# A change to a kernel

A Trainium2 kernel in raw Bass for eight cores. Each change is traced through the code before it is run; then its result is given, and at the end why.

## The inputs

From the reference program:

~~~python
kernel_name = 'mk_decoder_preln_d1_seqx_r4_9e0da5'
~~~

The reference program's inputs, by name, type and shape, before any split over the cores:

~~~text
x: float32 [32, 128, 256]
ctx_1024: float32 [32, 128, 256]
L0_attn_time_decay: float32 [256]
L0_attn_time_first: float32 [256]
L0_attn_time_mix_k: float32 [1, 1, 256]
L0_attn_time_mix_v: float32 [1, 1, 256]
L0_attn_time_mix_r: float32 [1, 1, 256]
L0_attn_W_key: float32 [256, 256]
L0_attn_W_value: float32 [256, 256]
L0_attn_W_receptance: float32 [256, 256]
L0_attn_W_output: float32 [256, 256]
L0_xattn_Wi: float32 [256, 256]
L0_xattn_bi: float32 [256]
L0_xattn_Wg: float32 [256, 256]
L0_xattn_bg: float32 [256]
L0_xattn_A: float32 [256, 256]
L0_xattn_Bm: float32 [256, 256]
L0_xattn_Wo: float32 [256, 256]
L0_xattn_bo: float32 [256]
L0_xattn_decay: float32 [1, 16, 1]
L0_ffn_w_gate: float32 [1024, 256]
L0_ffn_w_up: float32 [1024, 256]
L0_ffn_w_down: float32 [256, 1024]
~~~

## The kernel

This version passes the check below. Parts that the changes do not touch are left out, as marked.

~~~python
from collections import namedtuple
from contextlib import ExitStack
import concourse.bass as bass
from concourse import mybir
F32 = mybir.dt.float32
F16 = mybir.dt.float16
BF16 = mybir.dt.bfloat16
ALU = mybir.AluOpType
ACT = mybir.ActivationFunctionType
AX = mybir.AxisListType
CORES = 8
BATCH, T, D = 32, 128, 256
B = BATCH // CORES
INNER = 1024
P = 128
H = D // P
# ... lines 17 to 31 left out
TOKMAX = SMAX * B
Chunk = namedtuple("Chunk", "c p steps n first end seg set")
def make_chunks():
    out, t, seen = [], 0, {}
    for c, s in enumerate(STEPS):
        k = seen.get(s, 0)
        seen[s] = k + 1
        out.append(Chunk(c, c % 2, s, s * B, t, t + s, s + 1, (s, k % 2)))
        t += s
    return out
CHUNKS = make_chunks()
FIRST, SECOND, LAST = CHUNKS[0], CHUNKS[1], CHUNKS[-1]
SETS = sorted({s.set for s in CHUNKS})
# ... lines 45 to 58 left out
RING_STEPS = sorted([fill_step(j) for j in range(RING_READY, GROUPS)] + [keep_step(j) for j in range(GROUPS)]
                    + [s.end for s in CHUNKS[:-1]])
def ring_done(g):
    return 1 + RING_READY + sum(at <= g for at in RING_STEPS)
COLS = ["decay_rate", "first", "mix_k", "mix_v", "mix_r", "bi", "bg", "retain"]
def wait(eng, sem, value):
    if value > 0:
        eng.wait_ge(sem, value)
def run(step, start, pre, post, late, once, end):
    for piece, *part in start:
        piece(*part)
    for g in range(T):
        if step is not None:
            step(CHUNKS[[s.end > g for s in CHUNKS].index(True)], g)
# ... lines 73 to 75 left out
        for s in CHUNKS[:-1]:
            for at, piece, *part in (late if s.c == NCH - 2 else post):
                if s.end + at == g:
                    piece(s, *part)
        for s in CHUNKS[1:]:
# ... lines 81 to 83 left out
    for piece, *part in end:
# ... lines 85 to 93 left out
def decoder_layer(nc, x_d, ctx_d, cols_d, wk_d, wv_d, wr_d, wo_d, wi_d, wg_d, a_d, bm_d, wx_d,
                  bo_d, gate_d, up_d, down_d, out_d):
    with ExitStack() as ctx:
        def sb(name, shape, dt=F32):
            return ctx.enter_context(nc.sbuf_tensor(name, shape, dt))
        def sem(name):
            return ctx.enter_context(nc.semaphore(name))
        def sems(*names):
            return [sem(n) for n in names]
# ... lines 103 to 107 left out
        ps_a = bank("ps_a")
        ps_x = bank("ps_x")
        ps_f = bank("ps_f")
        ps_gu = pair(bank, "ps_gu")
        ps_ring = bank("ps_ring")
        cols = sb("cols", [P, len(COLS), H])
        wk, wv, wr, wo, wi, wg, wx = (sb(n, [P, H, D]) for n in ("wk", "wv", "wr", "wo", "wi", "wg", "wx"))
        w_now, w_before = ([sb(f"{n}{i}", [P, H, D]) for i in range(3)] for n in ("w_now", "w_before"))
        unmix = sb("unmix", [P, 3, H])
# ... lines 117 to 130 left out
        def seg_tile(name, s):
            return sb(f"{name}_{s[0]}_{s[1]}", [P, H, B, s[0] + 1])
        def step_tile(name, s):
            return sb(f"{name}_{s[0]}_{s[1]}", [P, H, B, s[0]])
        dec_seg = {n: sb(f"dec_seg{n}", [P, H, B, n + 1]) for n in sorted(set(STEPS))}
        kseg, vseg, oseg, aseg, bseg, bvseg, pseg, qseg = (
            {s: seg_tile(n, s) for s in SETS}
            for n in ("kseg", "vseg", "oseg", "aseg", "bseg", "bvseg", "pseg", "qseg"))
        taur1 = step_tile("taur1", FIRST.set)
        dif = [{s: step_tile(f"dif{i}", s) for s in SETS} for i in range(3)]
        taur, ratio, fp, fq, den, rec, num, numg = (
            {s: step_tile(n, s) for s in SETS} for n in ("taur", "ratio", "fp", "fq", "den", "rec", "num", "numg"))
        cin = sb("cin", [P, H, B, T])
        ret_dec = {n: sb(f"ret_dec{n}", [P, H, B, n + 1]) for n in sorted(set(STEPS))}
        cseg, rseg = ({s: seg_tile(n, s) for s in SETS} for n in ("cseg", "rseg"))
        xin = sb("xin", [P, NCH, D])
        x2bo = sb("x2bo", [P, NCH, D])
        xn1, x2, xn2, x3, xc3, ot = (pair(sb, n, [P, D]) for n in ("xn1", "x2", "xn2", "x3", "xc3", "ot"))
# ... lines 149 to 154 stand in the diff
        xqm, xqT = pair(sb, "xqm", [P, D], F16), pair(sb, "xqT", [P, H, P], BF16)
        am3, amc, ramc, qs, sgh, hsc = (pair(sb, n, [P, 1]) for n in ("am3", "amc", "ramc", "qs", "sgh", "hsc"))
        th = pair(sb, "th", [P, UW])
        eg = pair(sb, "eg", [P, UW])
        idle = sb("idle", [P, 1])
        eg_last = sb("eg_last", [P, UNITS, UW])
        hid, hqm = sb("hid", [P, INNER]), sb("hqm", [P, INNER], F16)
        amh, amax, rmax, qh = (sb(n, [P, w]) for n, w in (("amh", UNITS), ("amax", 1), ("rmax", 1), ("qh", 1)))
        hmax, dq = pair(sb, "hmax", [P, 1]), pair(sb, "dq", [P, 1])
        hqT = sb("hqT", [P, NK, P], BF16)
        ld_x = [sem(f"ld_x{c}") for c in range(NCH)]
        ld_small, ld_ctx, ld_bo = sems("ld_small", "ld_ctx", "ld_bo")
        stored = [sem(f"stored{c}") for c in range(NCH)]
        ld_w = {n: sem(f"ld_{n}") for n in ("wk", "wv", "wr", "wo", "wi", "wg", "a", "bm", "wx")}
        ld_ffn = sems("ld_gate", "ld_up", "ld_down")
        zeroed, s_const, s_ident16, s_exp_w, s_cols, s_wdec, s_seg = sems(
            "zeroed", "s_const", "s_ident16", "s_exp_w", "s_cols", "s_wdec", "s_seg")
        s_warm, s_retdec = sem("s_warm"), sem("s_retdec")
        s_sgh, s_hsc, s_dq = sems("s_sgh", "s_hsc", "s_dq")
        s_ab, s_prep, s_ahi, s_alo = sems("s_ab", "s_prep", "s_ahi", "s_alo")
        s_wsum, s_wtot, s_wmean, s_wscale, s_wround, s_wclip, s_wq = sems(
            "s_wsum", "s_wtot", "s_wmean", "s_wscale", "s_wround", "s_wclip", "s_wq")
# ... lines 177 to 182 stand in the diff
        s_dif = sems("s_dif_decay", "s_dif_key", "s_dif_bonus")
        s_kvr = sems("s_k", "s_v", "s_r")
        s_o, s_exp, s_q, s_p, s_bv, carried_o = sems("s_o", "s_exp", "s_q", "s_p", "s_bv", "carried_o")
        carried_q, carried_p, carried_r = sems("carried_q", "carried_p", "carried_r")
        s_fq, s_den, s_rec, s_fp, s_num, s_numg, s_y = sems("s_fq", "s_den", "s_rec", "s_fp", "s_num", "s_numg", "s_y")
        pe_att, s_x2, s_x2bo, pe_xn2T = sems("pe_att", "s_x2", "s_x2bo", "pe_xn2T")
        s_csq, s_retr, s_ret, pe_inp, s_inp, pe_gate, s_tau, s_ginp = sems(
            "s_csq", "s_retr", "s_ret", "pe_inp", "s_inp", "pe_gate", "s_tau", "s_ginp")
        s_hi, s_lo, pe_rec, s_state = sems("s_hi", "s_lo", "pe_rec", "s_state")
        s_ring = sem("s_ring")
        s_taur1, s_silu = sems("s_taur1", "s_silu")
        pe_wx, s_x3, s_am3, s_amc, s_ramc, s_qs, s_xqm, pe_xqT, s_xqT = sems(
            "pe_wx", "s_x3", "s_am3", "s_amc", "s_ramc", "s_qs", "s_xqm", "pe_xqT", "s_xqT")
        pe_gu, s_th, s_eg, s_h, s_amh, s_amax, s_hmax, s_rmax, s_qh = sems(
            "pe_gu", "s_th", "s_eg", "s_h", "s_amh", "s_amax", "s_hmax", "s_rmax", "s_qh")
        pe_hqT, pe_dn, s_out = sems("pe_hqT", "pe_dn", "s_out")
        HALVES = 2
        s_hq, s_hqT = ([sem(f"{n}{q}") for q in range(HALVES)] for n in ("s_hq", "s_hqT"))
        REC_PARTS = [0, 1, 2, 5, 8]
        def hb(t):
            return t.rearrange("p h b t -> p (h b) t")
        def flat(t):
            return t[:].rearrange("p h b t -> p (h b t)")
        def by_tb(t):
            return t.rearrange("p h b t -> p h t b")
        def tokens(t, s):
            return t[:, :, 0:s.n].rearrange("p h (t b) -> p h t b", b=B)
        def halves(ps, s):
            return ps[:, 0:H * s.n].rearrange("p (h n) -> p h n", h=H)
        def kvr_bank(s, i):
            return (ps_a, ps_f, ps_gu[0])[i] if s.c == 0 else ps_a
        def triples(first, n):
            a = first % RING * B * H * 3
            return ps_ring[:, a:a + n * B * H * 3].rearrange("p (b h i) -> p b h i", h=H, i=3)
        def spare_bank(g):
            return ps_rec[1 - CHUNKS[[s.end > g for s in CHUNKS].index(True)].p]
        def hidden_bank(s, u):
            return (*ps_gu, ps_a, ps_x)[u] if s is LAST else ps_gu[u % 2]
        def as_hbt(ps, s):
            return ps[:, 0:H * s.n].rearrange("p (h t b) -> p h b t", h=H, t=s.steps)
        def recs(chunks):
            return (len(REC_PARTS) - 1) * (chunks - 1) + 1 if chunks else 0
        def difference(eng, s, m):
            wait(eng, s_o, s.c + 1)
            before, now = hb(oseg[s.set][:, :, :, 0:s.steps]), hb(oseg[s.set][:, :, :, 1:s.seg])
            k = hb(kseg[s.set][:, :, :, 1:s.seg])
            a, b = ((before, now), (k, now), (before, k))[m]
            eng.tensor_tensor(hb(dif[m][s.set][:]), a, b, ALU.subtract).then_inc(s_dif[m], 1)
        def numerator(eng, s):
# ... lines 232 to 237 stand in the diff
            eng.tensor_tensor(tokens(yT[s.p], s), by_tb(numg[s.set][:]), by_tb(rec[s.set][:]),
                               ALU.mult).then_inc(s_y, 1)
        def normalise(eng, s, k, src, dst):
            n = s.n
            wait(eng, s_rs[k], s.c + 1)
            eng.tensor_scalar(dst, src, mv[k][s.p][0:n, 0:1], rs[k][s.p][0:n, 0:1], ALU.subtract, ALU.mult)\
                .then_inc(s_xn[k], 1)
        def norm1(eng, s):
            normalise(eng, s, 0, xin[0:s.n, s.c, :], xn1[s.p][0:s.n])
        def norm2(eng, s):
            normalise(eng, s, 1, x2[s.p][0:s.n], xn2[s.p][0:s.n])
        def gated_inp(eng, s):
            wait(eng, s_tau, s.c + 1)
            w = slice(0, s.n)
            eng.tensor_tensor(ginp[s.p][:, :, w], tau[s.p][:, :, w], inp[s.p][:, :, w], ALU.mult).then_inc(s_ginp, 1)
        def centre3(eng, s):
            wait(eng, s_mv[2], s.c + 1)
            eng.tensor_scalar(xc3[s.p][0:s.n], x3[s.p][0:s.n], mv[2][s.p][0:s.n, 0:1], None, ALU.subtract)\
                .then_inc(s_xn[2], 1)
        block = ctx.enter_context(nc.Block())
        @block.sync
        def _(sp):
            def load_x(s):
                sp.dma_start(xin[0:s.n, s.c, :], x_d[s.first * B:s.end * B]).then_inc(ld_x[s.c], 16)
            def weight(name, t, src):
# ... lines 263 to 272 stand in the diff
            weight("bm", ab, bm_d)
            sp.dma_start(bo[:], bo_d).then_inc(ld_bo, 16)
            weight("wi", wi, wi_d)
            weight("wg", wg, wg_d)
            for m, src in enumerate((gate_d, up_d, down_d)):
                sp.dma_start(w_in[:, m, :], src).then_inc(ld_ffn[m], 16)
            weight("wx", wx, wx_d)
            for s in CHUNKS[2:]:
                load_x(s)
            for s in CHUNKS:
                sp.wait_ge(s_out, s.c + 1)
                sp.dma_start(out_d[s.first * B:s.end * B], ot[s.p][0:s.n, :]).then_inc(stored[s.c], 16)
            for s in CHUNKS:
                sp.wait_ge(stored[s.c], 16)
        @block.gpsimd
        def _(pool):
# ... lines 289 to 294 left out
            pool.memset(xnT[:, :, 0:B], 0.0)
            first = CHUNKS[0].set
            pool.memset(kseg[first][:, :, :, 0:1], NEG)
            pool.memset(bseg[first][:, :, :, 0:1], 0.0)
            pool.memset(bvseg[first][:, :, :, 0:1], 0.0)
# ... lines 300 to 308 left out
            pool.tensor_scalar(ident16[:], ident[:], 1.0, 0.0, ALU.mult, ALU.add).then_inc(s_ident16, 1)
            def on_pool(piece):
                return lambda s, *part: piece(pool, s, *part)
            def denominator(s):
                wait(pool, s_fq, s.c + 1)
                pool.tensor_scalar(hb(den[s.set][:]), hb(fq[s.set][:]), 2.0, 2.0, ALU.mult, ALU.add).then_inc(s_den, 1)
            def rstd(s, k):
                n = s.n
                wait(pool, s_mv[k], s.c + 1)
                pool.tensor_tensor(ve[k][s.p][0:n], mv[k][s.p][0:n, 1:2], eps[0:n], ALU.add).then_inc(s_ve[k], 1)
                wait(pool, s_ve[k], s.c + 1)
                pool.tensor_tensor(rs[k][s.p][0:n], ve[k][s.p][0:n], nhalf[0:n], ALU.pow).then_inc(s_rs[k], 1)
            def gate_scales(s):
# ... lines 322 to 325 left out
                pool.tensor_scalar(sgh[p][0:n], amc[p][0:n], w_127[0:n, 0:1], 2.0 if s is LAST else 1.0, ALU.mult,
                                   ALU.mult).then_inc(s_sgh, 1)
                wait(pool, s_sgh, s.c + 1)
                pool.tensor_scalar(hsc[p][0:n], amc[p][0:n], w_127[0:n, 1:2],
                                   1.0 if s is LAST else sgh[p][0:n, 0:1], ALU.mult, ALU.mult).then_inc(s_hsc, 1)
# ... lines 331 to 336 left out
            def mix_weights_r(now):
                if now:
                    pool.wait_ge(ld_small, 16)
                    pool.wait_ge(ld_w["wr"], 16)
                else:
                    pool.wait_ge(s_unmix, 1)
                dst, done = (w_now[2], s_w_now[2]) if now else (w_before[2], s_w_before[2])
                for h in range(H):
                    share = cols[:, 4, h:h + 1] if now else unmix[:, 2, h:h + 1]
                    last = pool.tensor_scalar(dst[:, h], wr[:, h], share, 0.0, ALU.mult, ALU.add)
                last.then_inc(done, 1)
            def carry(s, t_from, t_to, ready, done):
                if s.c + 1 == NCH:
                    return
                wait(pool, ready, s.c + 1)
                pool.tensor_copy(hb(t_to[CHUNKS[s.c + 1].set][:, :, :, 0:1]),
                                 hb(t_from[s.set][:, :, :, s.steps:s.seg])).then_inc(done, 1)
# ... lines 354 to 361 stand in the diff
                pool.tensor_tensor(hb(numg[s.set][:]), hb(taur1[:]), hb(num[s.set][:]), ALU.mult).then_inc(s_numg, 1)
            def residual_bias(s):
                if s.c == 0:
                    pool.wait_ge(ld_bo, 16)
                wait(pool, s_x2, s.c + 1)
                pool.tensor_tensor(x2bo[0:s.n, s.c], x2[s.p][0:s.n], bo[0:s.n], ALU.add).then_inc(s_x2bo, 1)
            def ternary(m, j):
                pool.wait_ge(s_wclip, WPIECES * m + j + 1)
                w = slice(j * WP, (j + 1) * WP)
# ... lines 371 to 377 stand in the diff
            ], pre=[
                (-49, rstd, 0), (-30, on_pool(difference), 0), (-29, on_pool(difference), 1),
                (-28, on_pool(difference), 2), (-25, weigh), (-25, denominator), (-21, on_pool(numerator)),
                (-18, on_pool(quotient)), (-13, rstd, 1), (-5, carry, pseg, bvseg, s_p, carried_p), (-4, residual_bias),
                (-3, carry, qseg, bseg, s_q, carried_q), (-3, carry, oseg, kseg, s_o, carried_o),
                (-3, carry, rseg, cseg, s_retr, carried_r),
                (-3, on_pool(gated_inp)),
            ], post=[(5, on_pool(centre3)), (6, rstd, 2), (9, gate_scales), (32, down_scale)],
                late=[(5, on_pool(centre3)), (6, rstd, 2), (9, gate_scales), (26, down_scale)],
                once=[(4, residual_bias, FIRST)]
                + weight_pieces(ternary, TERNARY_AT),
# ... lines 389 to 394 stand in the diff
            def step(s, g):
                k = g - s.first
                wait(act, pe_rec, g + 1)
                if g == 0 or g in RING_STEPS:
                    act.wait_ge(s_ring, ring_done(g))
                if g == T - 1:
                    state = states[s.p][:, :, k * B:(k + 1) * B]
                else:
                    state = triples(g + 1, 1)[:, :, :, 2].rearrange("p b h -> p h b")
                act.activation(state, halves(ps_rec[s.p], s)[:, :, k * B:(k + 1) * B], ACT.Tanh,
                               scale=1.0 / PRE_SCALE).then_inc(s_state, 1)
            def mix_weights_now(i):
                act.wait_ge(ld_w[("wk", "wv")[i]], 16)
                for h in range(H):
                    last = act.activation(w_now[i][:, h], (wk, wv)[i][:, h], ACT.Copy, scale=cols[:, 2 + i, h:h + 1])
                last.then_inc(s_w_now[i], 1)
            def denominator(s):
                wait(act, s_fq, s.c + 1)
                act.activation(den[s.set][:], fq[s.set][:], ACT.Copy, scale=2.0, bias=2.0).then_inc(s_den, 1)
            def square_ctx(s):
                if s.c == 0:
                    act.wait_ge(ld_ctx, 16)
                act.activation(hb(cseg[s.set][:, :, :, 1:s.seg]), hb(cin[:, :, :, s.first:s.end]), ACT.Square)\
# ... lines 418 to 423 stand in the diff
                wait(act, pe_kvr[0], s.c + 1)
                act.activation(kseg[s.set][:, :, :, 1:s.seg], as_hbt(kvr_bank(s, 0), s), ACT.Copy).then_inc(s_kvr[0], 1)
            def evac_v(s):
                wait(act, pe_kvr[1], s.c + 1)
                act.activation(vseg[s.set][:, :, :, 1:s.seg], as_hbt(kvr_bank(s, 1), s), ACT.Copy).then_inc(s_kvr[1], 1)
            def evac_r(s):
                wait(act, pe_kvr[2], s.c + 1)
                act.activation(taur[s.set][:], as_hbt(kvr_bank(s, 2), s), ACT.Tanh, scale=0.5).then_inc(s_kvr[2], 1)
            def one_more(s):
                wait(act, s_kvr[2], s.c + 1)
                act.activation(taur1[:], taur[s.set][:], ACT.Copy, bias=1.0).then_inc(s_taur1, 1)
            def exp_decay(s):
# ... lines 436 to 438 left out
                for h in range(H):
                    last = act.activation(aseg[s.set][:, h, :, 1:s.seg], dif[0][s.set][:, h], ACT.Exp,
                                          bias=wdec[:, h:h + 1])
                last.then_inc(s_exp, 1)
            def exp_key(s):
                wait(act, s_dif[1], s.c + 1)
                act.activation(hb(bseg[s.set][:, :, :, 1:s.seg]), hb(dif[1][s.set][:]), ACT.Exp).then_inc(s_exp, 1)
            def exp_bonus(s):
                wait(act, s_dif[2], s.c + 1)
                for h in range(H):
                    last = act.activation(ratio[s.set][:, h], dif[2][s.set][:, h], ACT.Exp, bias=nfirst[:, h:h + 1])
                last.then_inc(s_exp, 1)
            def evac_inp(s):
                wait(act, pe_inp, s.c + 1)
                for h in range(H):
                    last = act.activation(inp[s.p][:, h, 0:s.n], halves(ps_x, s)[:, h], ACT.Identity,
                                          bias=cols[:, 5, h:h + 1])
                last.then_inc(s_inp, 1)
            def evac_gate(s):
                wait(act, pe_gate, s.c + 1)
                for h in range(H):
                    last = act.activation(tau[s.p][:, h, 0:s.n], halves(ps_x, s)[:, h], ACT.Tanh,
# ... lines 461 to 477 left out
            def evac_xq(s):
                wait(act, pe_xqT, s.c + 1)
                act.activation(xqT[s.p][:, :, 0:s.n], halves(ps_f, s), ACT.Identity, bias=nmagic16[:, 0:1])\
# ... lines 481 to 498 left out
                wait(act, pe_hqT, HALVES * (s.c - 1) + q + 1)
                w = slice(q * INNER // HALVES, (q + 1) * INNER // HALVES)
                act.activation(hqm[0:s.n, w], hid[0:s.n, w], ACT.Identity, scale=qh[0:s.n, 0:1],
                               bias=magic16[0:s.n, 0:1]).then_inc(s_hq[q], 1)
            def evac_hq(s, q):
                k = NK // HALVES
                wait(act, pe_hqT, HALVES * s.c + q + 1)
                wait(act, pe_dn, s.c)
                act.activation(hqT[:, k * q:k * (q + 1), 0:s.n],
# ... lines 508 to 515 stand in the diff
            ], pre=[
                (-47, evac_norm), (-33, evac_k), (-20, square_ctx), (-29, exp_decay), (-28, exp_key), (-27, exp_bonus), (-26, evac_v),
                (-21, evac_r), (-7, evac_inp), (-4, evac_gate),
            ], post=[
                (9, quantise_x), (11, evac_xq), (14, silu_tanh, 0), (15, silu_tanh, 1), (19, silu_tanh, 2),
                (26, silu_tanh, 3),
                (32, quantise_h, 0), (33, quantise_h, 1), (34, evac_hq, 0), (39, evac_hq, 1),
            ], late=[
                (9, quantise_x), (11, evac_xq), (14, silu_tanh, 0), (15, silu_tanh, 1), (19, silu_tanh, 2),
                (20, silu_tanh, 3), (26, quantise_h, 0), (27, quantise_h, 1), (28, evac_hq, 0), (29, evac_hq, 1),
            ], once=weight_pieces(weight_sum, SUM_AT, SUM_SCALAR) + weight_pieces(round_weights, ROUND_AT), end=[
# ... lines 527 to 529 left out
        def _(dve):
# ... lines 531 to 540 left out
            def step(s, g):
# ... lines 542 to 545 left out
                dve.scalar_tensor_tensor(out=gs_hi[q][:, :, :, 2],
                                         in0=tau[s.p][:, :, k * B:(k + 1) * B].rearrange("p h b -> p b h"), scalar=1.0,
                                         in1=triples(g, 1)[:, :, :, 2], op0=ALU.add, op1=ALU.mult).then_inc(s_hi, 1)
# ... lines 549 to 553 left out
            def fill(j):
                g = GROUP * j
                s = CHUNKS[[s.end > g for s in CHUNKS].index(True)]
                k = (g - s.first) * B
# ... lines 558 to 560 left out
                dve.tensor_scalar(triples(g, GROUP)[:, :, :, 1].rearrange("p b h -> p h b"),
                                  tau[s.p][:, :, k:k + GROUP * B], 1.0, None, ALU.add).then_inc(s_ring, 1)
            def keep(first, last):
                s = CHUNKS[[s.end >= first for s in CHUNKS].index(True)]
                n = last - first + 1
                k = (first - 1 - s.first) * B
                dve.tensor_copy(states[s.p][:, :, k:k + n * B],
                                triples(first, n)[:, :, :, 2].rearrange("p b h -> p h b")).then_inc(s_ring, 1)
            def keep_group(j):
                g = GROUP * j
                keep(g + (g in [0] + [s.end for s in CHUNKS]), g + GROUP - 1)
            def constants():
# ... lines 573 to 575 left out
                dve.tensor_scalar(nfirst[:], cols[:, 1, :], -1.0, None, ALU.mult)
                dve.tensor_scalar(bgh[:], cols[:, 6, :], 0.5, None, ALU.mult)
                dve.tensor_scalar(wdec[:], wdec[:], -1.0, None, ALU.mult).then_inc(s_wdec, 1)
                dve.wait_ge(s_wdec, 1)
                for n in dec_seg:
                    for h in range(H):
                        dve.tensor_scalar(dec_seg[n][:, h, :, 1:], dec_seg[n][:, h, :, 1:], wdec[:, h:h + 1], None,
                                          ALU.add)
                    last = dve.memset(dec_seg[n][:, :, :, 0:1], NEG)
                last.then_inc(s_seg, 1)
            def retention_decay():
                dve.wait_ge(s_retdec, len(ret_dec))
                for n in ret_dec:
                    for h in range(H):
                        last = dve.tensor_scalar(ret_dec[n][:, h, :, 1:], ret_dec[n][:, h, :, 1:], cols[:, 7, h:h + 1],
                                                 None, ALU.add)
                last.then_inc(s_seg, 1)
            def retention(s):
# ... lines 594 to 597 left out
                dve.tensor_tensor_scan(flat(rseg[s.set]), flat(ret_dec[s.steps]), flat(cseg[s.set]), 0.0,
                                       ALU.mult, ALU.add).then_inc(s_retr, 1)
            def recurrence_weights(part):
                if part == 0:
                    dve.wait_ge(ld_w["a"], 16)
                    dve.wait_ge(ld_w["bm"], 16)
                    dve.scalar_tensor_tensor(out=ab[:], in0=a32[:], scalar=0.5, in1=ab[:], op0=ALU.mult, op1=ALU.add)\
# ... lines 605 to 616 left out
            def weight_sum(m, j):
                dve.wait_ge(ld_ffn[m], 16)
                dve.tensor_reduce(w_sum[:, m, j:j + 1], w_in[:, m, j * WP:(j + 1) * WP], AX.X, ALU.add,
                                  apply_absolute_value=True).then_inc(s_wsum_vector, 1)
            def weight_totals(m0, m1):
                dve.wait_ge(s_wsum, len([m for m, _ in SUM_START + SUM_SCALAR if m < m1]))
                dve.wait_ge(s_wsum_vector, len([m for m, _ in SUM_VECTOR if m < m1]))
                dve.tensor_reduce(w_tot[:, m0:m1], w_sum[:, m0:m1, :], AX.X, ALU.add).then_inc(s_wpart, 1)
            def weight_scales(m0, m1):
                k = 1 if m0 == 0 else 2
                dve.wait_ge(s_wtot, k)
                dve.tensor_scalar(w_mean[:, m0:m1], ps_gu[0][:, m0:m1], 1.0 / (INNER * D), Q_MIN, ALU.mult, ALU.max)\
# ... lines 629 to 638 left out
            def stats(s, k, src):
                n = s.n
                dve.bn_stats(st[k][s.p][0:n], src).then_inc(s_st[k], 1)
                wait(dve, s_st[k], s.c + 1)
                dve.bn_aggr(mv[k][s.p][0:n], st[k][s.p][0:n]).then_inc(s_mv[k], 1)
            def on_dve(piece):
                return lambda s: piece(dve, s)
            def stats1(s):
                wait(dve, ld_x[s.c], 16)
                stats(s, 0, xin[0:s.n, s.c, :])
# ... lines 649 to 654 stand in the diff
                for h in range(H):
                    last = dve.tensor_scalar(w_before[i][:, h], (wk, wv)[i][:, h], unmix[:, i, h:h + 1], None, ALU.mult)
                last.then_inc(s_w_before[i], 1)
            def scan_max(s):
                if s.c == 0:
                    dve.wait_ge(s_seg, 3)
                wait(dve, s_kvr[0], s.c + 1)
                wait(dve, carried_o, s.c)
                dve.tensor_tensor_scan(flat(oseg[s.set]), flat(dec_seg[s.steps]), flat(kseg[s.set]), 0.0,
                                       ALU.add, ALU.max).then_inc(s_o, 1)
            def scan_q(s):
                wait(dve, s_exp, 3 * s.c + 2)
                wait(dve, carried_q, s.c)
                dve.tensor_tensor_scan(flat(qseg[s.set]), flat(aseg[s.set]), flat(bseg[s.set]), 0.0,
                                       ALU.mult, ALU.add).then_inc(s_q, 1)
            def scan_p(s):
                wait(dve, s_bv, s.c + 1)
                wait(dve, carried_p, s.c)
                dve.tensor_tensor_scan(flat(pseg[s.set]), flat(aseg[s.set]), flat(bvseg[s.set]), 0.0,
                                       ALU.mult, ALU.add).then_inc(s_p, 1)
            def bonus_q(s):
                wait(dve, s_exp, 3 * s.c + 3)
                wait(dve, s_q, s.c + 1)
                dve.scalar_tensor_tensor(out=hb(fq[s.set][:]), in0=hb(ratio[s.set][:]), scalar=RATIO_MAX,
                                         in1=hb(qseg[s.set][:, :, :, 0:s.steps]), op0=ALU.min, op1=ALU.mult)\
                    .then_inc(s_fq, 1)
            def bonus_p(s):
                wait(dve, s_p, s.c + 1)
                dve.scalar_tensor_tensor(out=hb(fp[s.set][:]), in0=hb(ratio[s.set][:]), scalar=RATIO_MAX,
                                         in1=hb(pseg[s.set][:, :, :, 0:s.steps]), op0=ALU.min, op1=ALU.mult)\
                    .then_inc(s_fp, 1)
            def reciprocal(s, j):
                wait(dve, s_den, s.c + 1)
                a, b = REC_PARTS[j:j + 2] if s.c else (REC_PARTS[0], REC_PARTS[-1])
                w = slice(*(H * B * s.steps * i // REC_PARTS[-1] for i in (a, b)))
                dve.reciprocal(flat(rec[s.set])[:, w], flat(den[s.set])[:, w])\
                    .then_inc(s_rec, 1)
            def gate_y(s):
                wait(dve, s_kvr[2], s.c + 1)
                wait(dve, s_num, s.c + 1)
                dve.scalar_tensor_tensor(out=hb(numg[s.set][:]), in0=hb(taur[s.set][:]), scalar=1.0,
                                         in1=hb(num[s.set][:]), op0=ALU.add, op1=ALU.mult).then_inc(s_numg, 1)
            def residual1(s):
                wait(dve, pe_att, s.c + 1)
                wait(dve, s_x2bo, s.c - 1)
                dve.tensor_tensor(x2[s.p][0:s.n], xin[0:s.n, s.c, :], ps_x[0:s.n, 0:D], ALU.add).then_inc(s_x2, 1)
# ... lines 701 to 703 left out
            def retained(s):
                wait(dve, pe_xn2T, s.c + 1)
                wait(dve, s_retr, s.c + 1)
                dve.tensor_tensor(tokens(ret[s.p], s),
                                  ps_x[:, 0:H * s.n].rearrange("p (h t b) -> p h t b", h=H, b=B),
                                  by_tb(rseg[s.set][:, :, :, 1:s.seg]), ALU.mult).then_inc(s_ret, 1)
            def residual2(s):
                wait(dve, pe_wx, s.c + 1)
                wait(dve, s_x2bo, s.c + 1)
                dve.tensor_tensor(x3[s.p][0:s.n], ps_f[0:s.n, 0:D], x2bo[0:s.n, s.c], ALU.add).then_inc(s_x3, 1)
# ... lines 714 to 731 left out
            def quantise_x(s):
                wait(dve, s_qs, s.c + 1)
                dve.tensor_scalar(xqm[s.p][0:s.n], xc3[s.p][0:s.n], qs[s.p][0:s.n, 0:1], MAGIC16, ALU.mult, ALU.add)\
                    .then_inc(s_xqm, 1)
            def gate_silu(s, u):
                wait(dve, s_th, UNITS * s.c + u + 1)
                wait(dve, s_h, UNITS * s.c + u - 1)
                dve.scalar_tensor_tensor(out=eg[u % 2][0:s.n], in0=th[u % 2][0:s.n], scalar=1.0,
                                         in1=hidden_bank(s, u)[0:s.n, 0:UW], op0=ALU.add, op1=ALU.mult)\
# ... lines 741 to 771 left out
            def residual3(s):
# ... lines 773 to 776 left out
                dve.scalar_tensor_tensor(out=ot[s.p][0:s.n], in0=ps_x[0:s.n, 0:D], scalar=dq[s.p][0:s.n, 0:1],
                                         in1=x3[s.p][0:s.n], op0=ALU.mult, op1=ALU.add).then_inc(s_out, 1)
            def quantise_h1(s):
                q = HALVES - 1
                wait(dve, s_qh, s.c + 1)
                wait(dve, pe_hqT, HALVES * s.c)
                w = slice(q * INNER // HALVES, (q + 1) * INNER // HALVES)
                dve.tensor_scalar(hqm[0:s.n, w], hid[0:s.n, w], qh[0:s.n, 0:1], MAGIC16, ALU.mult, ALU.add)\
                    .then_inc(s_hq[q], 1)
            def evac_hq1(s):
                q, k = HALVES - 1, NK // HALVES
                wait(dve, pe_hqT, HALVES * (s.c + 1))
                wait(dve, pe_dn, s.c)
                dve.tensor_scalar(hqT[:, k * q:k * (q + 1), 0:s.n],
# ... lines 791 to 800 stand in the diff
                (fill, 0),
            ], pre=[
                (-50, stats1), (-48, on_dve(norm1)), (-31, scan_max), (-26, scan_q), (-25, bonus_q), (-23, scan_p),
                (-23, reciprocal, 0), (-22, bonus_p), (-22, reciprocal, 1), (-21, reciprocal, 2),
                (-20, reciprocal, 3), (-19, gate_y), (-17, retention),
                (-15, residual1), (-14, stats2), (-12, on_dve(norm2)), (-10, retained),
            ], post=[
                (2, residual2), (3, stats3), (7, absmax3), (8, scales3),
                (16, gate_silu, 0), (17, hidden, 0), (19, gate_silu, 1), (19, hidden_max, 0), (20, hidden, 1),
                (21, hidden_max, 1), (21, gate_silu, 2), (22, hidden, 2), (23, hidden_max, 2), (28, gate_silu, 3),
# ... lines 811 to 816 left out
            ], once=[
# ... lines 818 to 821 left out
                + [(s.end, keep, s.end, s.end) for s in CHUNKS[:-1]]
                + weight_pieces(weight_sum, SUM_AT_VECTOR, SUM_VECTOR) + weight_pieces(clip_weights, CLIP_AT), end=[
# ... lines 824 to 829 left out
        def _(pe):
            pe.wait_ge(s_warm, 1)
            def keep_warm(n, spare=ps_rec[1], add=False):
                for a in range(0, n, WARM_N):
                    w = min(WARM_N, n - a)
                    pe.matmul(spare[:, 0:w], warm[:, 0:P], warm[:, 0:w], start=not add, stop=True,
                              skip_group_check=add)
            pe.wait_ge(s_ident16, 1)
            def step(s, g):
# ... lines 839 to 841 left out
                def out(m):
                    return ps_rec[s.p][:, m * s.n + k * B:m * s.n + (k + 1) * B]
# ... lines 844 to 846 left out
                for m in range(H):
                    for k2 in range(H):
                        for w in (a_hi, a_lo):
                            pe.matmul(out(m), w[:, k2, m * P:(m + 1) * P], gs_hi[q][:, :, k2, 2], start=False,
                                      stop=False, skip_group_check=True)
                wait(pe, s_lo, g)
                for m in range(H):
                    for k2 in range(H):
                        last = pe.matmul(out(m), a_hi[:, k2, m * P:(m + 1) * P], gs_lo[q][:, :, k2, 2], start=False,
                                         stop=(k2 == H - 1), skip_group_check=True)
                last.then_inc(pe_rec, 1)
            def transposes(dst, src, s):
                for h in range(H):
                    last = pe.transpose(dst[:, h * s.n:(h + 1) * s.n], src[0:s.n, h * P:(h + 1) * P],
                                        ident[0:s.n, 0:s.n])
                return last
            def project(dst, w, src, s, m):
                for k in range(H):
                    last = pe.matmul(halves(dst, s)[:, m], w[:, k, m * P:(m + 1) * P], src[:, k, 0:s.n],
                                     start=(k == 0), stop=(k == H - 1))
                return last
            def project_tokens(dst, w, src, s, k):
                return pe.matmul(dst[0:s.n, 0:D], src[:, k, 0:s.n], w[:, k, :], start=(k == 0), stop=(k == H - 1))
            def norm1_T(s):
# ... lines 871 to 879 stand in the diff
                w = (w_before if before else w_now)[i]
                a = s.first * B + (0 if before else B)
                for k in range(H):
                    last = pe.matmul(kvr_bank(s, i)[:, m * s.n:(m + 1) * s.n], w[:, k, m * P:(m + 1) * P],
                                     xnT[:, k, a:a + s.n], start=(not before and k == 0), stop=(before and k == H - 1))
                if m == H - 1 and before:
                    last.then_inc(pe_kvr[i], 1)
            def att_out(s, k):
                if k == 0:
                    if s.c == 0:
                        pe.wait_ge(ld_w["wo"], 16)
# ... lines 891 to 894 left out
                last = project_tokens(ps_x, wo, yT[s.p], s, k)
                if k == H - 1:
                    last.then_inc(pe_att, 1)
            def norm2_T(s):
                wait(pe, s_xn[1], s.c + 1)
                transposes(ps_x, xn2[s.p], s).then_inc(pe_xn2T, 1)
            def inp_mm(s, m):
                if m == 0:
                    if s.c == 0:
                        pe.wait_ge(ld_w["wi"], 16)
                    wait(pe, s_ret, s.c + 1)
                last = project(ps_x, wi, ret[s.p], s, m)
                if m == H - 1:
                    last.then_inc(pe_inp, 1)
            def gate_mm(s, m):
                if m == 0:
                    if s.c == 0:
                        pe.wait_ge(ld_w["wg"], 16)
                    wait(pe, s_inp, s.c + 1)
                last = project(ps_x, wg, inp[s.p], s, m)
                if m == H - 1:
                    last.then_inc(pe_gate, 1)
            def preactivation(s, gated, m):
                if m == 0:
# ... lines 919 to 922 left out
                    else:
                        wait(pe, s_state, CHUNKS[s.c - 1].first)
                w, src = ((ab, inp), (an, ginp))[gated]
                for k in range(H):
                    last = pe.matmul(halves(ps_rec[s.p], s)[:, m], w[:, k, m * P:(m + 1) * P], src[s.p][:, k, 0:s.n],
                                     start=(not gated and m == 0 and k == 0), stop=False, skip_group_check=True)
                if s is FIRST and gated and m == H - 1:
                    last.then_inc(pe_rec, 1)
            def state_out(s, k):
                if k == 0:
                    if s.c == 0:
                        pe.wait_ge(ld_w["wx"], 16)
                    if s is LAST:
                        pe.wait_ge(s_state, T)
                    pe.wait_ge(s_ring, ring_done(s.end))
                    wait(pe, s_xqT, s.c)
                last = project_tokens(ps_f, wx, states[s.p], s, k)
                if k == H - 1:
                    last.then_inc(pe_wx, 1)
            def weight_total(m0, m1):
                pe.wait_ge(s_wpart, 1 if m0 == 0 else 2)
                pe.matmul(ps_gu[0][:, m0:m1], ones[:], w_tot[:, m0:m1], start=True, stop=True).then_inc(s_wtot, 1)
            def xq_T(s):
                wait(pe, s_xqm, s.c + 1)
                for h in range(H):
                    last = pe.matmul(ps_f[:, h * s.n:(h + 1) * s.n], xqm[s.p][0:s.n, h * P:(h + 1) * P],
                                     ident16[0:s.n, 0:s.n], start=True, stop=True)
                last.then_inc(pe_xqT, 1)
            def gate_up(s, u):
# ... lines 952 to 958 left out
                elif s is not LAST:
# ... lines 960 to 966 left out
            def hidden_T(s, q):
                wait(pe, s_hq[q], s.c + 1)
                for k in range(NK // HALVES):
                    c = q * NK // HALVES + k
                    last = pe.matmul(ps_gu[q][:, k * s.n:(k + 1) * s.n], hqm[0:s.n, c * P:(c + 1) * P],
                                     ident16[0:s.n, 0:s.n], start=True, stop=True)
                last.then_inc(pe_hqT, 1)
            def down(s, q):
                if q == 0:
# ... lines 976 to 978 left out
                    if s is LAST:
                        wait(pe, s_h, UNITS * NCH)
                wait(pe, s_hqT[q], s.c + 1)
                for k in range(q * NK // HALVES, (q + 1) * NK // HALVES):
                    last = pe.matmul(ps_x[0:s.n, 0:D], hqT[:, k, 0:s.n], w_q[:, 2, k * D:(k + 1) * D],
# ... lines 984 to 1005 left out
            def all_kvr(s, i):
                return [(kvr, s, i, m, before) for m in range(H) for before in (False, True)]
# ... lines 1008 to 1010 left out
                       down: INNER // HALVES // P * D}
            placed = [(s.first + at, columns[piece]) for s in CHUNKS[1:] for at, piece, *_ in pre]
            placed += [(s.end + at, columns[piece]) for s in CHUNKS[:-1]
                       for at, piece, *_ in (late if s.c == NCH - 2 else post)]
            weight_sums = [(14, weight_total, 0, 2), (17, weight_total, 2, 3)]
            placed += [(at, columns[piece]) for at, piece, *_ in weight_sums]
            once = list(weight_sums)
            for g in range(T):
                missing = BUSY - sum(n for at, n in placed if at == g)
                if missing > 0:
# ... lines 1021 to 1027 stand in the diff
                (inp_mm, FIRST, 1), (keep_warm, WARM_N), (gate_mm, FIRST, 0), (gate_mm, FIRST, 1),
                (preactivation, FIRST, 0, 0), (preactivation, FIRST, 0, 1),
                (preactivation, FIRST, 1, 0), (preactivation, FIRST, 1, 1),
            ], pre=pre, post=post, late=late, once=once, end=[
                (state_out, LAST, 0), (state_out, LAST, 1), (keep_warm, 12 * WARM_N, ps_rec[0]), (xq_T, LAST),
                (keep_warm, 2 * WARM_N, ps_rec[0]), (gate_up, LAST, 0), (gate_up, LAST, 1), (gate_up, LAST, 2), (gate_up, LAST, 3),
                (keep_warm, 19 * WARM_N, ps_rec[0]), (hidden_T, LAST, 0), (hidden_T, LAST, 1), (keep_warm, 2 * WARM_N, ps_rec[0]),
                (down, LAST, 0), (down, LAST, 1)])
def kernel(**inputs):
    import numpy as np
# ... lines 1038 to 1045 left out
    cols = [get[a_ + "time_decay"], get[a_ + "time_first"], get[a_ + "time_mix_k"], get[a_ + "time_mix_v"],
            get[a_ + "time_mix_r"], get[x_ + "bi"], get[x_ + "bg"],
            np.repeat(get[x_ + "decay"].reshape(-1), D // get[x_ + "decay"].size)]
    shared = {
        "cols": np.stack([half_cols(c.reshape(-1)) for c in cols], axis=1),
        "wk": by_rows(get[a_ + "W_key"]), "wv": by_rows(get[a_ + "W_value"]),
# ... lines 1052 to 1060 left out
    for core in range(CORES):
        mine = slice(core * B, (core + 1) * B)
        feeds.append({
            "in_x": np.ascontiguousarray(get["x"][mine].transpose(1, 0, 2).reshape(T * B, D)),
            "in_ctx": np.ascontiguousarray(get["ctx_1024"][mine].reshape(B, T, H, P).transpose(3, 2, 0, 1)),
            **shared})
    nc = bacc.Bacc("TRN2", target_bir_lowering=False, num_devices=CORES)
    names = ["x", "ctx", "cols", "wk", "wv", "wr", "wo", "wi", "wg", "a", "bm", "wx", "bo", "gate", "up", "down"]
    args = [nc.dram_tensor(f"in_{n}", feeds[0][f"in_{n}"].shape, F32, kind="ExternalInput").ap() for n in names]
    out = nc.dram_tensor("out", (T * B, D), F32, kind="ExternalOutput").ap()
    decoder_layer(nc, *args, out)
    r = run_bass_kernel_spmd(nc, feeds, core_ids=list(range(CORES)))
    y = [r.results[c]["out"].reshape(T, B, D).transpose(1, 0, 2) for c in range(CORES)]
    return np.concatenate(y, axis=0)
~~~

## The check

Each version is built for the chip and then run in the instruction-level simulator with its race detector on. The run must end, and the outputs must be finite and agree with the reference within bounds. A version can fail by a data race, a semaphore race, a deadlock, NaN or inf, wrong values, a read of memory that it has not written, or a refusal by the build. The simulator fills memory that was never written with NaN and refuses most reads of bytes that still belong to an earlier tile.

## Change 1, to the kernel above

~~~diff
--- before.py
+++ after.py
@@ -149,6 +149,7 @@
         st, mv, ve, rs = ([pair(sb, f"{n}{k}", [P, w]) for k in range(3)]
                           for n, w in (("st", 6), ("mv", 2), ("ve", 1), ("rs", 1)))
         xnT = sb("xnT", [P, H, B + T * B])
+        xk_now, xkT = (sb(n, [P, H, FIRST.n]) for n in ("xk_now", "xkT"))
         yT, ret, inp, tau, ginp = (pair(sb, n, [P, H, TOKMAX]) for n in ("yT", "ret", "inp", "tau", "ginp"))
         states = pair(sb, "states", [P, H, TOKMAX])
         gs_hi, gs_lo = pair(sb, "gs_hi", [P, B, H, 3], F16), pair(sb, "gs_lo", [P, B, H, 3], F16)
@@ -177,6 +178,7 @@
         s_wpart, s_wsum_vector = sems("s_wpart", "s_wsum_vector")
         s_st, s_mv, s_ve, s_rs, s_xn = ([sem(f"{n}{k}") for k in range(3)]
                                         for n in ("s_st", "s_mv", "s_ve", "s_rs", "s_xn"))
+        s_xk_now, s_xkT, s_xnT_half = sems("s_xk_now", "s_xkT", "s_xnT_half")
         pe_xnT, s_xnT, s_unmix = sems("pe_xnT", "s_xnT", "s_unmix")
         s_w_now, s_w_before = ([sem(f"{n}_{i}") for i in "kvr"] for n in ("s_w_now", "s_w_before"))
         pe_kvr = sems("pe_k", "pe_v", "pe_r")
@@ -232,6 +234,9 @@
             wait(eng, s_fp, s.c + 1)
             eng.tensor_tensor(hb(num[s.set][:]), hb(fp[s.set][:]), hb(vseg[s.set][:, :, :, 1:s.seg]),
                                ALU.add).then_inc(s_num, 1)
+        def weighted(eng, s):
+            eng.tensor_tensor(hb(bvseg[s.set][:, :, :, 1:s.seg]), hb(bseg[s.set][:, :, :, 1:s.seg]),
+                              hb(vseg[s.set][:, :, :, 1:s.seg]), ALU.mult).then_inc(s_bv, 1)
         def quotient(eng, s):
             wait(eng, s_numg, s.c + 1)
             wait(eng, s_rec, recs(s.c + 1))
@@ -263,10 +268,9 @@
                 sp.dma_start(t[:], src).then_inc(ld_w[name], 16)
             load_x(CHUNKS[0])
             sp.dma_start(cols[:], cols_d).then_inc(ld_small, 16)
-            weight("wk", wk, wk_d)
             weight("wv", wv, wv_d)
+            load_x(CHUNKS[1])
             weight("wr", wr, wr_d)
-            load_x(CHUNKS[1])
             sp.dma_start(cin[:], ctx_d).then_inc(ld_ctx, 16)
             weight("wo", wo, wo_d)
             weight("a", a32, a_d)
@@ -354,8 +358,7 @@
             def weigh(s):
                 wait(pool, s_exp, 3 * s.c + 2)
                 wait(pool, s_kvr[1], s.c + 1)
-                pool.tensor_tensor(hb(bvseg[s.set][:, :, :, 1:s.seg]), hb(bseg[s.set][:, :, :, 1:s.seg]),
-                                   hb(vseg[s.set][:, :, :, 1:s.seg]), ALU.mult).then_inc(s_bv, 1)
+                weighted(pool, s)
             def gate_y(s):
                 wait(pool, s_taur1, s.c + 1)
                 wait(pool, s_num, s.c + 1)
@@ -371,7 +374,7 @@
                 pool.tensor_scalar(w_q[:, m, w], w_in[:, m, w], -MAGIC, 1.0, ALU.add, ALU.mult).then_inc(s_wq, 1)
             run(None, start=[
                 (rstd, FIRST, 0), (mix_weights_r, True), (mix_weights_r, False), (rstd, SECOND, 0),
-                (weigh, FIRST), (numerator, pool, FIRST), (gate_y, FIRST),
+                (numerator, pool, FIRST), (gate_y, FIRST),
                 (carry, FIRST, oseg, kseg, s_o, carried_o), (carry, FIRST, qseg, bseg, s_q, carried_q),
                 (carry, FIRST, pseg, bvseg, s_p, carried_p), (rstd, FIRST, 1),
                 (carry, FIRST, rseg, cseg, s_retr, carried_r),
@@ -389,6 +392,7 @@
                 end=[(rstd, LAST, 2), (gate_scales, LAST), (down_scale, LAST)])
         @block.scalar
         def _(act):
+            act.dma_start(wk[:], wk_d).then_inc(ld_w["wk"], 16)
             act.wait_ge(ld_small, 16)
             act.activation(wdec[:], cols[:, 0, :], ACT.Exp).then_inc(s_exp_w, 1)
             act.wait_ge(s_ident16, 1)
@@ -418,6 +422,10 @@
                     .then_inc(s_csq, 1)
             def evac_norm(s):
                 wait(act, pe_xnT, s.c + 1)
+                if s is FIRST:
+                    act.activation(xnT[:, 0, B:B + s.end * B], halves(ps_a, s)[:, 0], ACT.Copy).then_inc(s_xnT_half, 1)
+                    act.activation(xnT[:, 1, B:B + s.end * B], halves(ps_a, s)[:, 1], ACT.Copy).then_inc(s_xnT, 1)
+                    return
                 act.activation(xnT[:, :, B + s.first * B:B + s.end * B], halves(ps_a, s), ACT.Copy)\
                     .then_inc(s_xnT, 1)
             def evac_k(s):
@@ -508,8 +516,8 @@
                                ps_gu[q][:, 0:k * s.n].rearrange("p (k n) -> p k n", k=k),
                                ACT.Identity, bias=nmagic16[:, 0:1]).then_inc(s_hqT[q], 1)
             run(step, start=[
-                (mix_weights_now, 0), (evac_norm, FIRST), (mix_weights_now, 1), (evac_k, FIRST),
-                (exp_decay, FIRST), (evac_v, FIRST), (exp_key, FIRST), (exp_bonus, FIRST), (denominator, FIRST),
+                (evac_norm, FIRST), (mix_weights_now, 1), (mix_weights_now, 0), (evac_k, FIRST),
+                (exp_decay, FIRST), (exp_key, FIRST), (exp_bonus, FIRST), (evac_v, FIRST), (denominator, FIRST),
                 (evac_norm, SECOND), (evac_r, FIRST), (one_more, FIRST), (square_ctx, FIRST),
             ] + [(weight_sum, *mj) for mj in SUM_START] + [
                 (evac_k, SECOND), (evac_inp, FIRST), (evac_gate, FIRST),
@@ -649,6 +657,19 @@
             def unmixed():
                 dve.wait_ge(ld_small, 16)
                 dve.tensor_scalar(unmix[:], cols[:, 2:5, :], -1.0, 1.0, ALU.mult, ALU.add).then_inc(s_unmix, 1)
+            def mix_keys(s):
+                dve.wait_ge(s_unmix, 1)
+                for h in range(H):
+                    dve.wait_ge((s_xnT_half, s_xnT)[h], 1)
+                    dve.tensor_scalar(xk_now[:, h], xnT[:, h, B:B + s.n], cols[:, 2, h:h + 1], None, ALU.mult)\
+                        .then_inc(s_xk_now, 1)
+                    dve.wait_ge(s_xk_now, h + 1)
+                    dve.scalar_tensor_tensor(out=xkT[:, h], in0=xnT[:, h, 0:s.n], scalar=unmix[:, 0, h:h + 1],
+                                             in1=xk_now[:, h], op0=ALU.mult, op1=ALU.add).then_inc(s_xkT, 1)
+            def weigh(s):
+                wait(dve, s_exp, 3 * s.c + 2)
+                wait(dve, s_kvr[1], s.c + 1)
+                weighted(dve, s)
             def mix_weights_before(i):
                 dve.wait_ge(s_unmix, 1)
                 dve.wait_ge(ld_w[("wk", "wv")[i]], 16)
@@ -791,10 +812,12 @@
                                   ps_gu[q][:, 0:k * s.n].rearrange("p (k n) -> p k n", k=k), -MAGIC16, None, ALU.add)\
                     .then_inc(s_hqT[q], 1)
             run(step, start=[
-                (stats1, FIRST), (unmixed,), (norm1, dve, FIRST), (mix_weights_before, 0), (constants,),
-                (mix_weights_before, 1), (retention_decay,), (stats1, SECOND), (scan_max, FIRST),
+                (stats1, FIRST), (unmixed,), (norm1, dve, FIRST), (constants,),
+                (mix_keys, FIRST), (mix_weights_before, 1), (mix_weights_before, 0),
+                (retention_decay,), (stats1, SECOND), (scan_max, FIRST),
                 (difference, dve, FIRST, 0), (difference, dve, FIRST, 1), (difference, dve, FIRST, 2),
-                (norm1, dve, SECOND), (scan_q, FIRST), (bonus_q, FIRST), (scan_p, FIRST), (bonus_p, FIRST),
+                (norm1, dve, SECOND), (scan_q, FIRST), (bonus_q, FIRST), (weigh, FIRST), (scan_p, FIRST),
+                (bonus_p, FIRST),
                 (reciprocal, FIRST, 0), (quotient, dve, FIRST), (retention, FIRST), (residual1, FIRST),
                 (stats2, FIRST), (norm2, dve, FIRST), (retained, FIRST), (recurrence_weights, 0),
                 (recurrence_weights, 1), (recurrence_weights, 2), (recurrence_weights, 3), (gated_inp, dve, FIRST),
@@ -871,9 +894,18 @@
                 wait(pe, s_xn[0], s.c + 1)
                 wait(pe, *((s_kvr[0], 1) if s is SECOND else (s_kvr[2], s.c)))
                 transposes(ps_a, xn1[s.p], s).then_inc(pe_xnT, 1)
+            def mixed_keys(s, k):
+                if k == 0:
+                    pe.wait_ge(ld_w["wk"], 16)
+                wait(pe, s_xkT, k + 1)
+                for m in range(H):
+                    last = pe.matmul(halves(kvr_bank(s, 0), s)[:, m], wk[:, k, m * P:(m + 1) * P], xkT[:, k],
+                                     start=(k == 0 and m == 0), stop=(k == H - 1), skip_group_check=True)
+                if k == H - 1:
+                    last.then_inc(pe_kvr[0], 1)
             def kvr(s, i, m, before):
                 if m == 0 and not before:
-                    if s.c == 0:
+                    if s.c == (i == 0):
                         pe.wait_ge(s_w_now[i], 1)
                         pe.wait_ge(s_w_before[i], 1)
                     wait(pe, *((s_xnT, s.c + 1), (s_kvr[0], s.c + 1), (s_kvr[1], s.c + 1))[i if s.c else 0])
@@ -1021,7 +1053,7 @@
                     once.append((g, keep_warm, missing, spare_bank(g),
                                  any(s.first - 5 <= g < s.first for s in CHUNKS[1:])))
             run(step, start=[(norm1_T, FIRST)]
-                + all_kvr(FIRST, 0) + all_kvr(FIRST, 1) + all_kvr(FIRST, 2)
+                + [(mixed_keys, FIRST, 0), (mixed_keys, FIRST, 1)] + all_kvr(FIRST, 1) + all_kvr(FIRST, 2)
                 + [(norm1_T, SECOND), (keep_warm, 2 * WARM_N)] + all_kvr(SECOND, 0)
                 + [(keep_warm, 4 * WARM_N), (att_out, FIRST, 0), (att_out, FIRST, 1),
                 (keep_warm, 6 * WARM_N), (norm2_T, FIRST), (keep_warm, 2 * WARM_N), (inp_mm, FIRST, 0),
~~~

### Trace

1. Hunks in order.
 - `xk_now`, `xkT`: new SBUF tiles `[P, H, FIRST.n]` F32.
 - `s_xk_now`, `s_xkT`, `s_xnT_half`: three new semaphores.
 - `weighted(eng, s)`: the product into `bvseg`, counting `s_bv`, moved into a shared helper.
 - SP loads: `wk` removed from SP, `load_x(CHUNKS[1])` moved before `wr`.
 - Pool: `weigh` calls the helper; `(weigh, FIRST)` leaves the Pool start list.
 - ACT: issues the `wk` DMA itself; `evac_norm` for FIRST becomes two activations, counting `s_xnT_half` and then `s_xnT`; start list reordered, with `evac_v` after `exp_bonus`.
 - DVE: `mix_keys` and `weigh` added, start list reordered.
 - PE: `mixed_keys` replaces `all_kvr(FIRST, 0)`; the wait condition in `kvr` becomes `s.c == (i == 0)`.

2. Operands of `mix_keys`. `tensor_scalar` takes `cols[:, 2, h:h + 1]`, an fp32 per-partition scalar, as other passing calls do. `scalar_tensor_tensor` takes `xnT` and `xk_now`, both SBUF and both from partition 0. `unmix[:, 0]` is 1 minus `cols[:, 2]`, which is `mix_k`. The result is `mix_k*now + (1-mix_k)*before`, with `now` at columns B to B+n and `before` at 0 to n. The arithmetic matches the old split weights.

3. Who writes `xnT[:, :, 0:B]` before DVE reads it? Pool does, with `pool.memset(xnT[:, :, 0:B], 0.0)`, ahead of the instruction counting `s_ident16` and of the first `rstd`. DVE reaches `mix_keys` after `norm1`, which waits `s_rs[0]` from Pool. `xnT[:, 0, B:]` is covered by `s_xnT_half` and `xnT[:, 1, B:]` by `s_xnT`. `cols` is covered by `ld_small` in `unmixed`, and `unmix` by `s_unmix`. Inside `mix_keys`, `s_xk_now >= h+1` separates the two DVE operations. For SBUF every read has its writer ordered.

4. Values of `mixed_keys`. For k=0, m=0, `start=True` clears the written bits of the whole bank on the quadrants written; m=1 with `start=False` then finds clear bits and overwrites. For k=1 both halves accumulate. The Trainium skill states this for `first_mm`, the whole 2 KiB bank being one zero region. The sums are right, and `pe_kvr[0]` rises to 1 after k=1.

5. Which bank does it write, and who still reads it? `kvr_bank(s, 0)` with `s.c == 0` gives `ps_a`. `norm1_T(FIRST)` put the transposes into the same `ps_a` with `transposes(ps_a, xn1[s.p], s)`, half 0 at columns 0 to n and half 1 at n to 2n. ACT empties it with two instructions: the read of `halves(ps_a, s)[:, 0]` counts `s_xnT_half`, and the read of `halves(ps_a, s)[:, 1]` counts `s_xnT`.

6. The waits of PE before k=0. They are `pe.wait_ge(ld_w["wk"], 16)` and `wait(pe, s_xkT, 1)`. The first `s_xkT` increment comes from DVE at h=0, whose waits are `s_unmix`, `s_xnT_half >= 1` and `s_xk_now >= 1`. `s_xnT` is awaited only at h=1, after that increment has been issued. So `s_xkT = 1` proves ACT finished reading half 0 and says nothing of half 1.

7. With k=0, PE runs m=0 into `ps_a[:, 0:n]` and m=1 into `ps_a[:, n:2n]`. The m=1 write covers exactly the bytes that the second activation reads. Could another wait close it? The `wk` semaphore comes from a DMA issued at the head of ACT's queue, ahead of `evac_norm`, so its completion proves nothing about the later activation. Earlier PE waits (`s_warm`, `s_ident16`, `s_xn[0]`) precede `pe_xnT` and hence precede the ACT read. In the version before, `kvr(FIRST, 0, ...)` waited `s_xnT >= 1`, which followed the whole evacuation; that wait went out with the removed `all_kvr(FIRST, 0)`, and the first remaining one is in `kvr(FIRST, 1, ...)`, after both `mixed_keys`.

8. Even m=0, in columns 0 to n, shares bank and quadrants with ACT's read of half 1. The Trainium skill says that a TensorE write and a ScalarE read on one bank and quadrant at the same time raise a collision. Two DVE operations stand between, so in time the read of half 1 may well end first, but no semaphore makes it so. For k=1, `s_xkT >= 2` follows `s_xnT`, so that trip is ordered.

9. `kvr` condition. For i=0, `s.c == True` means chunk 1, so `s_w_now[0]` and `s_w_before[0]` are awaited at SECOND, their first reader. For i=1 and 2, `s.c == 0`. For FIRST the index is 0, so `s_xnT >= 1` is still awaited. Those waits are sound.

10. `weigh` on DVE. It waits `s_exp >= 2` and `s_kvr[1] >= 1`. ACT makes `s_exp` 1, 2, 3 and then `evac_v`. DVE issues the three differences before `scan_q`, so ACT's exponentials do not wait on anything behind `weigh`. `scan_p` waits `s_bv >= 1`. The Pool start list loses the waits `s_exp >= 2` and `s_kvr[1] >= 1`; `numerator` reads `vseg`, and its `s_fp` wait follows `bonus_p`, `scan_p` and `weigh`, so `s_kvr[1]` is implied. Pool's later `weigh(SECOND)` needs SECOND's exponentials, which depend on DVE work after FIRST's scans, so the increments of `s_bv` are ordered.

11. Cycles at start. ACT `evac_norm` needs PE `norm1_T`; DVE `mix_keys` needs ACT; PE `mixed_keys` needs DVE; ACT `evac_k` needs PE. `mix_weights_now(1)` and `mix_weights_before(1)` come ahead of `evac_k` and `scan_max`, so PE's `kvr(FIRST, 1)` finds its weights. `norm1(SECOND)` needs Pool's `rstd(SECOND, 0)`, which waits `s_mv[0]` from `stats1(SECOND)`, placed earlier on DVE. No cycle is visible.

12. Weighing. Steps 5 to 8 show a PE write of `ps_a` and an ACT read of the same bytes with no semaphore path between them, on every schedule. Values would probably survive by timing, but a detector of unordered accesses should report it. No build refusal, deadlock or unwritten read was found. The forecast is a data race on `ps_a` between `mixed_keys(FIRST, 0)` and the second activation of `evac_norm(FIRST)`.

Verdict before the run: it fails with a data race (chance of passing: 6 in 100).

### Result

The version failed with a data race.

~~~text
PsumBankConflict: PSUM bank conflict (core 0): PE WRITE(ps_a) and the earlier Activation READ(ps_a) both use PSUM bank 2, partitions 0-31, and nothing orders them: the earlier instruction is Activation instruction #4 and engine PE is only synchronized with Activation instructions through #3.
Prior Instruction I-340 : ACT Activation out=[dt.float32@xnT_set+520:[[1032, 128], [1, 128]]] in=[dt.float32@ps_a_set+128:[[512, 128], [1, 128]], 0, 1, 0] func=ActivationFunctionType.Copy  update:S[s_xnT]++1
Current Instruction I-2057 :  PE Matmult wait:S[s_xkT]>=1 out=[dt.float32@ps_a_set:[[512, 128], [1, 128]]] in=[dt.float32@xkT_set:[[256, 128], [1, 128]], dt.float32@wk_set:[[512, 128], [1, 128]]] start_tensor_calc=True stop_tensor_calc=False tile_size=(128, 128) tile_position=(0, 0) 
~~~

## Trying a fix

Step 7 found it: PE I-2057, awaiting only `s_xkT` >= 1, writes `ps_a` while Activation #4 (I-340, counting `s_xnT`) may read it; PE is ordered only through #3. A wait for `s_xnT` in `mixed_keys` also covers the shared bank of step 8.

~~~diff
--- before.py
+++ after.py
@@ -898,4 +898,5 @@
                 if k == 0:
                     pe.wait_ge(ld_w["wk"], 16)
+                    pe.wait_ge(s_xnT, 1)
                 wait(pe, s_xkT, k + 1)
                 for m in range(H):
~~~

`s_xnT` reaches 1 when the second activation ends, and the first one precedes it on the same engine, so both reads of `ps_a` come before the first PE write. The activation needs only `pe_xnT`, already issued, so no cycle arises. The later `s_xnT` increment follows the counted one on Activation. The remaining risk is a hidden fault in the reordered start lists; steps 9 to 11 found none. Chance of passing: 90 in 100.

The patched version passed the check.

The run confirms that waiting for `s_xnT` cures the fault in the simulator; the patched version was not run on a chip. The k=0 products lose their overlap with the second evacuation; DVE's mixing of half 0 keeps its own. A free bank in `kvr_bank` is another place. I-2057 itself carries only the wait `s_xkT` >= 1, as the message shows; `pe.wait_ge(ld_w["wk"], 16)` stands before it on PE and does not order the second activation's read. I-2057 is step 8's m=0 write, not step 7's m=1.

## Why change 1 failed

The deciding rule is in the Trainium skill: accesses by two engines to one PSUM bank and quadrant must be ordered, even when their bytes differ. The removed `kvr(FIRST, 0, …)` had waited for `s_xnT`, which protected these lines before the change.

A chip would be exposed too: the skill page says that a TensorE write beside a ScalarE read raises `PSUM_COLLISION` and spoils the read. Whether they meet in time behind two DVE operations is not run.

The trace in hindsight. The forecast was right. Steps 5 to 8 decided it, step 6 above all. The reported pair is the one in step 8, m=0 in disjoint columns of the same bank; step 7's m=1 write onto the read's own bytes is equally unordered but comes after it in PE's issue order, so the message stops before it. Step 12's "Values would probably survive by timing" is a guess and not run. The failing run settles step 7's question whether any earlier wait covers the second activation: none does. The patched version passed, so the check found no second fault behind the first.

To carry over. When one PSUM evacuation is split in two and its consumer starts on the first half, check that every TensorE write to the quadrants of that bank still being read, whatever its columns, is ordered after the last read or goes to another bank.
